# A change to a kernel

A Trainium2 kernel in raw Bass for eight cores. Each change is traced through the code before it is run; then its result is given, and at the end why.

## The inputs

From the reference program:

~~~python
kernel_name = 'mk_seq_preln_d1_jaxref_1024_7ed302'
def setup_inputs(seed: int = 0):
    np.random.seed(seed)
    _w = jnp.asarray
    def _L0_attn_setup():
        import jax, jax.numpy as jnp
        import numpy as np
        H = 16
        LN_EPS = 1e-05
        def _layernorm(x, g, b):
            mu = jnp.mean(x, axis=-1, keepdims=True)
            var = jnp.mean(jnp.square(x - mu), axis=-1, keepdims=True)
            return (x - mu) * jax.lax.rsqrt(var + LN_EPS) * g + b
        key = jax.random.key(seed)
        ks = jax.random.split(key, 4)
        B, T, D = (32, 1024, 1024)
        s = 1.0 / np.sqrt(D)
        return {'x': jax.random.normal(ks[0], (B, T, D), dtype=jnp.float32), 'ln_g': jnp.ones((D,), jnp.float32), 'ln_b': jnp.zeros((D,), jnp.float32), 'Wq': jax.random.normal(ks[1], (D, D), dtype=jnp.float32) * s, 'bq': jnp.zeros((D,), jnp.float32), 'Wk': jax.random.normal(ks[2], (D, D), dtype=jnp.float32) * s, 'bk': jnp.zeros((D,), jnp.float32), 'Wv': jax.random.normal(ks[3], (D, D), dtype=jnp.float32) * s, 'bv': jnp.zeros((D,), jnp.float32)}
    _L0_attn_in = _L0_attn_setup()
    def _L0_ffn_setup():
        import jax, jax.numpy as jnp
        import numpy as np
        DIM = 1024
        HIDDEN = 3072
        SCALE = 1.0 / 127.0
        def _dequant(w_int, dtype):
            return w_int.astype(dtype) * jnp.asarray(SCALE, dtype)
        key = jax.random.key(seed)
        k_x, k_g, k_u, k_d = jax.random.split(key, 4)
        x = jax.random.normal(k_x, (4, 2048, DIM), dtype=jnp.float32)
        w_gate = jax.random.randint(k_g, (HIDDEN, DIM), -127, 128, dtype=jnp.int32)
        w_up = jax.random.randint(k_u, (HIDDEN, DIM), -127, 128, dtype=jnp.int32)
        w_down = jax.random.randint(k_d, (DIM, HIDDEN), -127, 128, dtype=jnp.int32)
        return {'x': x, 'w_gate': w_gate, 'w_up': w_up, 'w_down': w_down}
    _L0_ffn_in = _L0_ffn_setup()
    _d = {
        "L0_attn_x": _L0_attn_in["x"],
        "L0_attn_ln_g": _L0_attn_in["ln_g"],
        "L0_attn_ln_b": _L0_attn_in["ln_b"],
        "L0_attn_Wq": _L0_attn_in["Wq"],
        "L0_attn_bq": _L0_attn_in["bq"],
        "L0_attn_Wk": _L0_attn_in["Wk"],
        "L0_attn_bk": _L0_attn_in["bk"],
        "L0_attn_Wv": _L0_attn_in["Wv"],
        "L0_attn_bv": _L0_attn_in["bv"],
        "L0_ffn_w_gate": _L0_ffn_in["w_gate"],
        "L0_ffn_w_up": _L0_ffn_in["w_up"],
        "L0_ffn_w_down": _L0_ffn_in["w_down"],
    }
    _x0 = _d["L0_attn_x"]
    _d["L0_attn_x"] = jax.random.normal(jax.random.fold_in(jax.random.key(seed), 1), (16, 2048, 1024), dtype=_x0.dtype)
    del _x0
    return _d
~~~

## The kernel

This version passes the check below. Parts that the changes do not touch are left out, as marked.

~~~python
import numpy as np
import concourse.bass as bass
import concourse.mybir as mybir
from concourse.bass_utils import run_bass_kernel_spmd
F32 = mybir.dt.float32
BF16 = mybir.dt.bfloat16
I32 = mybir.dt.int32
AF = mybir.ActivationFunctionType
AX = mybir.AxisListType
OP = mybir.AluOpType
NCORES = 8
T = 2048
D = 1024
HID = 3072
NSEQ = 2
TOK = NSEQ * T
NCH = TOK // 128
CPS = T // 128
# ... lines 19 to 27 stand in the diff
    def __init__(self, nc):
        self.nc = nc
        self.queue = {e: [] for e in self.ENGINES}
        self.count = {}
        self.handle = {}
        for name in self.SIGNAL.values():
            self._sem(name)
# ... lines 35 to 43 left out
    def op(self, eng, fn, *after, signal=True):
        if not signal:
            self.queue[eng].append((_flat(after), fn, None, 0))
            return None
        h, tok = self._bump(self.SIGNAL[eng], 1)
        self.queue[eng].append((_flat(after), fn, h, 1))
        return tok
    def dma(self, eng, sem, out, in_, *after):
        h, tok = self._bump("d_" + sem, 16)
        self.queue[eng].append((_flat(after), lambda e: e.dma_start(out=out, in_=in_), h, 16))
        return tok
# ... lines 55 to 72 left out
def _flat(tokens):
    out = []
    for t in tokens:
        if t is None:
# ... lines 77 to 79 left out
        else:
            out.append(t)
    return out
class Slots:
    def __init__(self, n):
        self.n = n
        self.free = [[] for _ in range(n)]
def build():
    nc = bass.Bass("TRN2", target_bir_lowering=False)
    def din(name, shape, dt=F32):
        return nc.dram_tensor(name, shape, dt, kind="ExternalInput").ap()
    def scratch(name, shape, dt):
        return nc.dram_tensor(name, shape, dt, kind="Internal").ap()
    x_in = din("x", [TOK, D])
    g_in = din("ln_g", [128, NDT])
    b_in = din("ln_b", [128, NDT])
    w_in = {w: din("W" + w, [NDT, 128, D]) for w in "qkv"}
# ... lines 97 to 110 stand in the diff
    s_m = scratch("s_m", [NSEQ, D], F32)
    arena = nc.alloc_sbuf_tensor("arena", [128, 207 * KB], mybir.dt.uint8)
    base = nc.lookup_mloc(arena).addr
    def A(name, shape, dt, kb):
        return nc.alloc_sbuf_tensor_at(name, shape, dt, offset=base + int(kb * KB)).ap()
    ident = A("ident_f", [128, 128], F32, 0)
    ones = A("ones", [128, 128], F32, 0.5)
    identb = A("ident_b", [128, 128], BF16, 1)
    st = A("st", [128, NCH, 12], F32, 1.25)
    st3 = A("st3", [128, NCH, 6], F32, 2.75)
# ... lines 121 to 126 left out
    bst = A("bst", [128, 2, 12], F32, 4)
    rq = A("rq", [128, 2, 16], F32, 4.25)
    mrow = A("mrow", [NDT, NSEQ, 128], F32, 4.5)
    att = A("att", [128, NSEQ, NDT, 130], F32, 8)
# ... lines 131 to 145 stand in the diff
    xt = A("xt", [128, 8, 2, NDT, 128], BF16, 128.5)
    x1 = A("x1", [128, 2, D], F32, 160.5)
    wkst = A("wkst", [128, NDT, D], F32, 84.5)
    t1 = A("t1", [128, D], F32, 168.5)
    hl1 = A("hl1", [128, 2, D], BF16, 172.5)
    bk_bc = A("bk_bc", [128, D], F32, 176.5)
    bv_bc = A("bv_bc", [128, D], F32, 180.5)
# ... lines 153 to 174 stand in the diff
    pfree = [[] for _ in range(8)]
    turn = [0]
    def next_bank():
        i = turn[0] % 4
        turn[0] += 1
        return i
    def mm(out, lhsT, rhs, start, stop, *after, signal=False):
        return P.op("tensor", lambda e: e.matmul(out, lhsT, rhs, start=start, stop=stop,
                                                 skip_group_check=True), *after, signal=signal)
    def group(pairs, *after, bank=None):
        i = next_bank() if bank is None else bank
        tok = None
        for n, (lhsT, rhs) in enumerate(pairs):
            last = n == len(pairs) - 1
            tok = mm(pb[i], lhsT, rhs, n == 0, last, *((list(after) + pfree[i]) if n == 0 else ()),
                     signal=last)
        return i, tok
    def dve(fn, *after):
        return P.op("vector", fn, *after)
    def act(fn, *after):
        return P.op("scalar", fn, *after)
    def pool(fn, *after):
        return P.op("gpsimd", fn, *after)
    xs = Slots(4)
    xtok = {}
    def load_x(c, i):
        xtok[c] = P.dma("sync", f"x{i}", xbuf(i), x_in[c * 128:(c + 1) * 128, :], xs.free[i])
    load_x(0, 0)
    c_id = P.dma("gpsimd", "c0", ident, ident_in[:, :])
# ... lines 204 to 208 left out
    def moments(src, dst, i, *after):
        a = dve(lambda e: e.bn_stats(out=bst[:, i, 0:6], in_=src[:, 0:512]), *after, bfree[i])
        b = dve(lambda e: e.bn_stats(out=bst[:, i, 6:12], in_=src[:, 512:1024]))
        g = dve(lambda e: e.bn_aggr(out=dst[:, 0:2],
                                    in_=bst[:, i, :].rearrange("p (g x) -> p g x", x=6)), a, b)
        bfree[i] = [g]
        return g
# ... lines 216 to 229 left out
    tfree = [[], []]
    hlfree = [[], []]
    def normal(src, scale, shift, j, *after):
        t, hl = tbuf[j], hlbuf[j]
        a = act(lambda e: e.activation(out=t, in_=src, func=AF.Identity, bias=shift, scale=scale),
                *after, tfree[j])
        b = dve(lambda e: e.tensor_copy(out=hl[:, 0], in_=t), a, hlfree[j])
        d = dve(lambda e: e.tensor_sub(out=hl[:, 1], in0=t, in1=hl[:, 0]), b)
        tfree[j] = [d]
        return a, d
    def turned(j, ready, dst, *after):
        hl = hlbuf[j]
        out = []
        for v in range(2):
            for k in range(NDT):
                tok = P.op("tensor", lambda e, v=v, k=k: e.transpose(
                    pbb[v][:, k * 128:(k + 1) * 128], hl[:, v, k * 128:(k + 1) * 128], identb),
                    *((ready, c_idb, pfree[6 + v]) if k == 0 else ()), signal=k == NDT - 1)
            flat = dst[:, v].rearrange("p a b -> p (a b)")
            if v == 0:
                m = act(lambda e, flat=flat, v=v: e.copy(flat, pbb[v]), tok, *after)
            else:
                m = dve(lambda e, flat=flat, v=v: e.tensor_copy(out=flat, in_=pbb[v]), tok, *after)
            pfree[6 + v] = [m]
            out.append(m)
        hlfree[j] = [tok]
        return out
# ... lines 257 to 260 left out
    def weight_pair(w, slot, k, buf, ld):
        hi = act(lambda e: e.activation(out=wsl[slot][:, 0, k, :], in_=buf, func=AF.Copy,
                                        scale=g_col[:, k:k + 1]), ld, c_g, wfree[slot])
        lo = dve(lambda e: e.scalar_tensor_tensor(out=wsl[slot][:, 1, k, :], in0=buf,
# ... lines 265 to 276 left out
    def weight_tile(w, slot, k):
        i = nst[0] % 2
        nst[0] += 1
        buf = stage[:, i, :]
# ... lines 281 to 283 left out
        stg.free[i] = [wtok[w][-1]]
    wsum = {}
    wtok = {w: [] for w in "qkv"}
    def bias_row(w, dst, src, banks=(None, None)):
        nonlocal accfree
        ld = P.dma("sync", "brow" + w, dst, src.partition_broadcast(128))
        out = []
        for h in range(2):
            hs = slice(h * 512, (h + 1) * 512)
            i, tok = group([(ones, acc[:, hs])], c_ones, wsum[w], bank=banks[h])
            m = dve(lambda e, i=i, hs=hs: e.tensor_add(out=dst[:, hs], in0=dst[:, hs], in1=pb[i]),
                    tok, ld)
            pfree[i] = [m]
            out.append(m)
        accfree = [tok]
        return out
    def bias_col(w):
        nonlocal accfree
        ld = P.dma("sync", "bqc", bq_in_col, bq_in[:, :])
        i = next_bank()
        for k in range(NDT):
            tok = mm(pb[i][:, k:k + 1], acc[:, k * 128:(k + 1) * 128], ones[:, 0:1], True, True,
                     *((wsum[w], pfree[i]) if k == 0 else ()), signal=k == NDT - 1)
        m = dve(lambda e: e.tensor_add(out=bq_col, in0=bq_in_col, in1=pb[i][:, 0:NDT]), tok, ld)
        pfree[i] = [m]
        accfree = [tok]
        return m
    def project(w, slot, tile, h, *after, bank=None):
        hs = slice(h * 512, (h + 1) * 512)
        pairs = []
        for k in range(NDT):
# ... lines 315 to 327 stand in the diff
    xstore = {}
    xready = {}
    kfree = [[], []]
    kstore = {}
# ... lines 332 to 335 left out
    def prep_a(c):
        sready[c] = stats(c, c % 4)
    def prep_b(c):
        s = st[:, c, :]
        a, nready[c] = normal(xbuf(c % 4), s[:, 7:8], s[:, 9:10], c % 2, sready[c][0])
        xs.free[c % 4] = [a]
    def prep_c(c):
        i = c % 8
        xready[c] = turned(c % 2, nready[c], xt[:, i], xts.free[i])
        xstore[c] = P.dma("gpsimd", f"xst{i}", s_xT[c],
                          xt[:, i].rearrange("p v a b -> p (v a b)"), xready[c])
    def max_done(s):
        out = []
        for h in range(2):
            i = next_bank()
            for j in range(4):
                k = 4 * h + j
                tok = P.op("tensor", lambda e, i=i, j=j, k=k: e.transpose(
                    pb[i][:, j * 128:(j + 1) * 128], kmax[:, s, k * 128:(k + 1) * 128], ident),
                    *((kmtok[s], c_id, pfree[i]) if j == 0 else ()), signal=j == 3)
            m = dve(lambda e, i=i, h=h: e.tensor_reduce(
                out=mcol[:, s, 4 * h:4 * h + 4], in_=pb[i].rearrange("p (a b) -> p a b", b=128),
                axis=AX.X, op=OP.max), tok)
# ... lines 359 to 364 left out
        pfree[i] = [m]
# ... lines 366 to 378 left out
    first = [next_bank(), next_bank()]
    for k in range(NDT):
# ... lines 381 to 385 left out
        for h in range(2):
            for n, (a, b) in enumerate(((0, 0), (0, 1), (1, 0))):
                tok = mm(pb[first[h]], xt[:, 0, a, k, :], wsl[0][:, b, k, h * 512:(h + 1) * 512],
                         k == 0 and n == 0, k == NDT - 1 and n == 2,
                         *((wtok["k"][k], xready[0]) if n == 0 else ()),
                         signal=k == NDT - 1 and n == 2)
# ... lines 392 to 408 left out
    klast = None
    for c in range(NCH):
# ... lines 411 to 416 left out
        ev = []
        for h in range(2):
            hs = slice(h * 512, (h + 1) * 512)
            pi, tok = early[c][h] if c in early else project("k", 0, xt[:, i], h, xready[c])
# ... lines 421 to 426 left out
        xts.free[i] = [tok, xstore[c]]
        klast = tok
# ... lines 429 to 444 left out
    kls = Slots(3)
    for i in range(3):
        kls.free[i] = []
    klk = {}
# ... lines 449 to 452 left out
    ekready = {}
    vready = {}
    attready = {}
    def load_k(c):
        i = c % 3
        klk[c] = P.dma("sync", f"kl{i}", kl[:, i, :], s_k[c * 128:(c + 1) * 128, :], kstore[c], kls.free[i])
# ... lines 459 to 468 left out
        kls.free[i] = [b]
# ... lines 470 to 473 left out
        ekready[c] = (b, estok)
    def attend(c):
        s, j = c // CPS, c % 2
        b0 = 4 + 2 * s
        for p in range(NDT):
            tok = mm(pb[b0 + p // 4][:, (p % 4) * 128:(p % 4 + 1) * 128],
# ... lines 480 to 482 left out
                     signal=p == NDT - 1)
# ... lines 484 to 488 left out
    def sums_done(s):
        nonlocal esfree
        i = next_bank()
        for p in range(NDT):
            tok = mm(pb[i][:, p:p + 1], esum[:, p * 128:(p + 1) * 128], ones[:, 0:1], True, True,
                     *((estok, c_ones, pfree[i]) if p == 0 else ()), signal=p == NDT - 1)
        esfree = [tok]
        r = dve(lambda e: e.reciprocal(out=rk[:, s, :], in_=pb[i][:, 0:NDT]), tok)
        pfree[i] = [r]
        rkready[s] = r
    def attend_done(s, last):
# ... lines 500 to 502 left out
        for n in range(2):
            for q in range(2):
                ps = slice(64 * q, 64 * q + 64)
                m = dve(lambda e, n=n, q=q, ps=ps: e.tensor_tensor(
                    out=att[ps, s, 4 * n:4 * n + 4, 64 * q:64 * q + 64],
                    in0=pb[b0 + n][ps, :].rearrange("p (a b) -> p a b", b=128)[:, :, 64 * q:64 * q + 64],
                    in1=rk[ps, s, 4 * n:4 * n + 4].unsqueeze(2).to_broadcast([64, 4, 64]),
                    op=OP.mult), r, last, c_att)
                out.append(m)
            pfree[b0 + n] = [out[-2], out[-1]]
        attready[s] = out
    for c in range(4):
        load_xt(32 + c, c)
# ... lines 516 to 521 stand in the diff
        if c + 4 < NCH:
            load_xt(32 + c + 4, c + 4)
        if c + 2 < NCH:
            load_k(c + 2)
        ev = []
        for h in range(2):
            hs = slice(h * 512, (h + 1) * 512)
            pi, tok = project("v", 1, xt[:, i], h, xready[c])
            m = dve(lambda e, pi=pi, hs=hs, c=c: e.tensor_add(
                out=vs[:, c % 2, hs], in0=pb[pi], in1=bv_bc[:, hs]), tok, c_bv, vfree[c % 2])
            pfree[pi] = [m]
            ev.append(m)
            if h == 0 and c > 0:
                attend(c - 1)
            if h == 0 and (c + 1) % CPS == 0:
                sums_done(c // CPS)
            if h == 0 and c + 1 < NCH:
                exps(c + 1)
        vready[c] = ev
        xts.free[i] = [tok]
        if 1 <= c <= NDT:
# ... lines 543 to 590 stand in the diff
        src = pb[b][:, 0:130 * m_].rearrange("p (a b) -> p a b", b=130)
        a = dve(lambda e: e.reciprocal(out=r.rearrange("p (a b) -> p a b", b=2), in_=src[:, :, 128:130]), tok)
        m = dve(lambda e: e.tensor_tensor(
            out=yt[:, 384 * n:384 * n + 128 * m_].rearrange("p (a l) -> p a l", l=64),
            in0=src[:, :, 0:128].rearrange("p a (h l) -> p a h l", l=64),
            in1=r.rearrange("p (a b) -> p a b", b=2).unsqueeze(3).to_broadcast([128, m_, 2, 64]),
            op=OP.mult), a, ytfree)
        pfree[b] = [m]
# ... lines 599 to 651 stand in the diff
            pairs = []
            for d in range(NDT):
                for a, v in ((0, 0), (0, 1), (1, 0)):
                    pairs.append((wsl[0][:, a, d, es], xt[:, s0:s0 + 4, v, d, :]))
            pi, tok = group(pairs, wtok["q"][-1], [xready[4 * b + j] for j in range(4)])
            i = nq % 3
            nq += 1
            m = act(lambda e, pi=pi, i=i, k=k: e.activation(out=qs[:, i, :], in_=pb[pi], func=AF.Exp,
                                                            bias=bq_col[:, k:k + 1]), tok, c_bq, qfree[i])
# ... lines 661 to 758 stand in the diff
    return nc
_NC_CACHE = {}
def kernel(**inputs):
    def arr(name, dt=np.float32):
        return np.asarray(inputs[name], dtype=dt)
    x = np.ascontiguousarray(arr("L0_attn_x"))
    B = x.shape[0]
    per = B // NCORES
    if "main" not in _NC_CACHE:
        _NC_CACHE["main"] = build()
    nc = _NC_CACHE["main"]
    def cols(v):
# ... lines 771 to 779 stand in the diff
        "Wq": wt("L0_attn_Wq"),
        "Wk": wt("L0_attn_Wk"),
        "Wv": wt("L0_attn_Wv"),
# ... lines 783 to 790 stand in the diff
    for c in range(NCORES):
        m = dict(common)
        m["x"] = np.ascontiguousarray(x[c * per:(c + 1) * per].reshape(per * x.shape[1], x.shape[2]))
        in_maps.append(m)
    res = run_bass_kernel_spmd(nc, in_maps, core_ids=list(range(NCORES)))
    out = np.concatenate([np.asarray(r["out"]) for r in res.results], axis=0)
    return out.reshape(B, x.shape[1], x.shape[2])
~~~

## The check

Each version is built for the chip and then run in the instruction-level simulator with its race detector on. The run must end, and the outputs must be finite and agree with the reference within bounds. A version can fail by a data race, a semaphore race, a deadlock, NaN or inf, wrong values, a read of memory that it has not written, or a refusal by the build. The simulator fills memory that was never written with NaN and refuses most reads of bytes that still belong to an earlier tile.

## Change 1, to the kernel above

~~~diff
--- before.py
+++ after.py
@@ -19,9 +19,22 @@
 NDT = D // 128
 NHC = HID // 128
 NBLK = TOK // 512
+NPAIR = NHC // 2
+NSB = TOK // 1024
 EPS = 1e-5
 QS = 1.0 / 127.0
 KB = 1024
+SEQ = (3, 2, 1, 5, 4, 7, 6)
+BANK = {3: "P", 2: "Q", 1: "R", 5: "P", 4: "Q", 7: "R", 6: "T"}
+ASUM = {1: (11, 22, OP.add), 2: (21, 22, OP.add), 5: (11, 12, OP.add),
+        6: (21, 11, OP.subtract), 7: (12, 22, OP.subtract)}
+BSUM = {1: (11, 22, OP.add), 3: (12, 22, OP.subtract), 4: (21, 11, OP.subtract),
+        6: (11, 12, OP.add), 7: (21, 22, OP.add)}
+APLAIN = {3: 11, 4: 22}
+BPLAIN = {2: 11, 5: 22}
+APLACE = {1: 0, 2: 1, 5: 2, 6: 3, 7: 4, 3: 5, 4: 6}
+BPLACE = {1: 0, 3: 1, 4: 2, 6: 3, 7: 4, 2: 5, 5: 6}
+WBLOCK = {11: 5, 22: 6, 12: 7, 21: 8}
 class Prog:
     ENGINES = ("sync", "gpsimd", "vector", "scalar", "tensor")
     SIGNAL = {"tensor": "te", "vector": "dv", "scalar": "ac", "gpsimd": "po"}
@@ -97,14 +110,15 @@
     bq_in = din("bq", [128, NDT])
     bk_in = din("bk", [D])
     bv_in = din("bv", [D])
-    wgu_in = din("wgu", [NHC, 128, 2 * D], I32)
-    wd_in = din("wd", [128, NHC * D], I32)
+    wgu_in = din("wgu", [NPAIR, 2, 128, 4 * 512], I32)
+    wd_in = din("wd", [NPAIR, 128, 4 * 512], I32)
     ident_in = din("ident", [128, 128])
     out_hbm = nc.dram_tensor("out", [TOK, D], F32, kind="ExternalOutput").ap()
-    s_wgu = scratch("s_wgu", [NHC, 128, 2 * D], BF16)
-    s_wd = scratch("s_wd", [128, NHC * D], BF16)
+    s_wgu = scratch("s_wgu", [NPAIR, 2, 128, 7 * 512], BF16)
+    s_wd = scratch("s_wd", [7, 128, NPAIR, 512], BF16)
     s_xT = scratch("s_xT", [NCH, 128, 2 * D], BF16)
-    s_hT = scratch("s_hT", [NCH, 128, 2 * D], BF16)
+    s_n = scratch("s_n", [NSB, 7, 4, 128, D], BF16)
+    s_g = scratch("s_g", [NCH // 2, 7, 128, NPAIR, 256], BF16)
     s_k = scratch("s_k", [TOK, D], F32)
     s_qT = scratch("s_qT", [NDT, 128, TOK], F32)
     s_h = scratch("s_h", [TOK, D], F32)
@@ -131,15 +145,19 @@
     x0 = A("x0", [128, 2, D], F32, 16.5)
     t0 = A("t0", [128, D], F32, 24.5)
     hl0 = A("hl0", [128, 2, D], BF16, 28.5)
-    ht = A("ht", [128, 2, NDT, 128], BF16, 32.5)
-    qc = A("qc", [128, 2, NDT, 128], F32, 36.5)
-    rb = A("rb", [128, D], F32, 44.5)
-    yt = A("yt", [128, D], F32, 48.5)
     kst = A("kst", [128, 2, D], F32, 32.5)
     kmax = A("kmax", [128, NSEQ, D], F32, 40.5)
     ek = A("ek", [128, 2, D], F32, 32.5)
     vs = A("vs", [128, 2, D], F32, 40.5)
     esum = A("esum", [128, D], F32, 48.5)
+    qc = A("qc", [128, 2, NDT, 128], F32, 24.5)
+    rb = A("rb", [128, D], F32, 32.5)
+    yt = A("yt", [128, D], F32, 36.5)
+    ty = A("ty", [128, D], F32, 40.5)
+    nb = A("nb", [128, 4, 512], F32, 44.5)
+    nsum = A("nsum", [128, 2, 512], F32, 116.5)
+    npr = A("npr", [128, 2, 2, 512], BF16, 120.5)
+    wb = [A(f"wb{i}", [128, 9, 512], BF16, kb) for i, kb in enumerate((160.5, 169.5, 16.5))]
     wsl = [A(f"w{i}", [128, 2, NDT, D], BF16, 52.5 + 32 * i) for i in range(2)]
     stage = A("stage", [128, 2, D], F32, 116.5)
     acc = A("acc", [128, D], F32, 124.5)
@@ -153,22 +171,21 @@
     m_bc = A("m_bc", [128, NSEQ, D], F32, 184.5)
     kl = A("kl", [128, 3, D], F32, 192.5)
     qs = A("qs", [128, 3, 512], F32, 192.5)
-    wd_a = A("wd_a", [128, 16, D], BF16, 52.5)
-    ring = A("ring", [128, 6, 2, NDT, 128], BF16, 84.5)
-    ost = A("ost", [128, 2, 512], F32, 108.5)
-    h1 = A("h1", [128, 2, D], F32, 112.5)
-    h_b = A("h_b", [128, 4, 2, 512], BF16, 120.5)
-    h_a = A("h_a", [128, 16, 2, 512], BF16, 128.5)
-    hx = A("hx", [128, 4, 2, NDT, 128], BF16, 160.5)
-    wd_b = A("wd_b", [128, 8, D], BF16, 176.5)
-    h_c = A("h_c", [128, 4, 2, 512], BF16, 192.5)
-    gt = A("gt", [128, 3, 512], F32, 200.5)
+    nx = [A(f"nx{i}", [128, 4, 2, 4, 128], BF16, 160.5 + 8 * i if i < 4 else 84.5 + 8 * (i - 4))
+          for i in range(7)]
+    ring = [A(f"ring{i}", [128, 7, 4, 128], BF16, kb) for i, kb in enumerate((108.5, 198.5, 52.5, 59.5))]
+    hf = A("hf", [128, 9, 512], F32, 66.5)
+    ho = A("ho", [128, 7, 4, 2, 128], BF16, 128.5)
+    ps = A("ps", [128, 2, 3, 512], F32, 142.5)
+    gt = [A(f"gt{i}", [128, 512], F32, kb) for i, kb in enumerate((124.5, 126.5, 154.5, 156.5))]
+    wdn = [A(f"wdn{i}", [128, NPAIR, 512], BF16, kb)
+           for i, kb in enumerate((16.5, 28.5, 40.5, 160.5, 172.5, 84.5, 96.5))]
+    hring = [A(f"hr{i}", [128, NPAIR, 2, 128], BF16, kb)
+             for i, kb in enumerate((108.5, 198.5, 116.5, 52.5, 58.5, 64.5, 70.5))]
+    h1 = [A(f"h1{i}", [128, 2, D], F32, kb) for i, kb in enumerate((184.5, 76.5))]
+    ost = A("ost", [128, 4, 512], F32, 128.5)
     def xbuf(i):
         return x0[:, i, :] if i < 2 else x1[:, i - 2, :]
-    def hid(hc):
-        return h_a[:, hc] if hc < 16 else (h_b[:, hc - 16] if hc < 20 else h_c[:, hc - 20])
-    def wdown(hc):
-        return wd_a[:, hc] if hc < 16 else wd_b[:, hc - 16]
     pb = [nc.alloc_psum_tensor(f"pb{i}", [128, 512], F32).ap() for i in range(8)]
     pbb = [pb[6 + v].bitcast(BF16) for v in range(2)]
     P = Prog(nc)
@@ -315,13 +332,33 @@
             for a, b in ((0, 0), (0, 1), (1, 0)):
                 pairs.append((tile[:, a, k, :], wsl[slot][:, b, k, hs]))
         return group(pairs, wtok[w][-1], *after, bank=bank)
-    cast = []
-    def cast_piece(n):
-        if n < NHC:
-            cast.append(P.dma("gpsimd", "cast", s_wgu[n], wgu_in[n]))
-        elif n < NHC + 12:
-            s = slice((n - NHC) * 2 * D, (n - NHC + 1) * 2 * D)
-            cast.append(P.dma("gpsimd", "cast", s_wd[:, s], wd_in[:, s]))
+    wbs = Slots(3)
+    wbl = {}
+    wbsum = {}
+    wgu_st = {}
+    wd_st = {}
+    NPIECE = 3 * NPAIR
+    def piece_load(n):
+        i = n % 3
+        src = wgu_in[n // 2, n % 2] if n < 2 * NPAIR else wd_in[n - 2 * NPAIR]
+        wbl[n] = P.dma("gpsimd", f"wb{i}", wb[i][:, 5:9, :].rearrange("p a b -> p (a b)"), src, wbs.free[i])
+    def piece_sum(n):
+        buf = wb[n % 3]
+        sums, place = (ASUM, APLACE) if n < 2 * NPAIR else (BSUM, BPLACE)
+        wbsum[n] = [dve(lambda e, m=m, a=a, b=b, op=op: e.tensor_tensor(
+            out=buf[:, place[m], :], in0=buf[:, WBLOCK[a], :], in1=buf[:, WBLOCK[b], :], op=op),
+            wbl[n], wbs.free[n % 3]) for m, (a, b, op) in sums.items()]
+    def piece_store(n):
+        i = n % 3
+        if n < 2 * NPAIR:
+            t = P.dma("sync", f"wbs{i}", s_wgu[n // 2, n % 2], wb[i][:, 0:7, :].rearrange("p a b -> p (a b)"),
+                      wbsum[n])
+            wgu_st[n] = t
+        else:
+            t = P.dma("sync", f"wbs{i}", s_wd[:, :, n - 2 * NPAIR, :].transpose([1, 0, 2]), wb[i][:, 0:7, :],
+                      wbsum[n])
+            wd_st[n - 2 * NPAIR] = t
+        wbs.free[i] = [t]
     sready = {}
     nready = {}
     xts = Slots(8)
@@ -516,6 +553,10 @@
     for c in range(2):
         load_k(c)
     exps(0)
+    kend = [klast, kfree[0], kfree[1], tfree, hlfree, ev, xs.free]
+    for i in range(3):
+        wbs.free[i] = kend
+    piece_load(0)
     c_bq = None
     for c in range(NCH):
         i = c % 8
@@ -543,48 +584,56 @@
             weight_tile("q", 0, c - 1)
         if c == NDT + 1:
             c_bq = bias_col("q")
-        if c % 2 == 0:
-            cast_piece(c)
-            cast_piece(c + 1)
+        for n in range(max(c, 2 * c - 28), max(c + 1, 2 * c - 26)):
+            if n + 1 < NPIECE:
+                piece_load(n + 1)
+            piece_sum(n)
+            if n > 0:
+                piece_store(n - 1)
+    piece_store(NPIECE - 1)
     attend(NCH - 1)
     vlast = tok
-    cast_piece(32)
-    cast_piece(33)
-    cast_piece(34)
-    cast_piece(35)
+    klast3 = list(kls.free[0]) + list(kls.free[1]) + list(kls.free[2])
+    vend = [vlast, vready[NCH - 1], klast3]
     qstore = {}
     hstore = {}
-    htstore = {}
     qcs = Slots(2)
     qcl = {}
     rbfree = []
     ytfree = []
-    htfree = []
+    tyfree = []
+    nbfree = []
     rbtok = {}
     yparts = {}
-    hready = {}
-    n3 = {}
-    first_y = [True]
-    def y_load(c):
-        nonlocal rbfree
-        i = c % 2
-        extra = [attready[1], ekready[NCH - 1][1]] if first_y[0] else []
-        first_y[0] = False
-        load_x(c, i)
+    yorder = [8 * b + 4 * h + j for b in range(NSB) for j in range(4) for h in range(2)]
+    ystart = [attready[1], ekready[NCH - 1][1], vend, wbs.free]
+    ysl = {c: n % 2 for n, c in enumerate(yorder)}
+    nstore = {}
+    nbtok = {}
+    nsfree = [[ystart], [ystart]]
+    npfree = [[ystart], [ystart]]
+    nread = []
+    def y_fetch(c):
+        i = ysl[c]
+        extra = ystart if c in yorder[:2] else []
+        xtok[c] = P.dma("sync", f"x{i}", x0[:, i, :], x_in[c * 128:(c + 1) * 128, :], xs.free[i], extra)
         qcl[c] = P.dma("sync", f"qc{i}", qc[:, i], s_qT[:, :, c * 128:(c + 1) * 128].transpose([1, 0, 2]),
                        [qstore[(k, c // 4)] for k in range(NDT)], qcs.free[i], extra)
-        rbtok[c] = act(lambda e: e.activation(out=rb, in_=xbuf(i), func=AF.Identity,
+    def y_base(c):
+        nonlocal rbfree
+        i = ysl[c]
+        rbtok[c] = act(lambda e: e.activation(out=rb, in_=x0[:, i, :], func=AF.Identity,
                                               bias=st[:, c, 8:9], scale=st[:, c, 10:11]),
-                       xtok[c], sready[c], rbfree, extra)
+                       xtok[c], sready[c], rbfree, ystart if c == yorder[0] else [])
         xs.free[i] = [rbtok[c]]
         yparts[c] = []
     def y_part(c, n):
         nonlocal ytfree
-        s, i = c // CPS, c % 2
-        b = 4 + n % 2
-        ps = range(3 * n, min(3 * n + 3, NDT))
-        m_ = len(ps)
-        for j, p in enumerate(ps):
+        s, i = c // CPS, ysl[c]
+        b = 6 + n % 2
+        heads = range(3 * n, min(3 * n + 3, NDT))
+        m_ = len(heads)
+        for j, p in enumerate(heads):
             tok = mm(pb[b][:, j * 130:(j + 1) * 130], qc[:, i, p, :], att[:, s, p, :], j == 0, True,
                      *((qcl[c], attready[s], pfree[b]) if j == 0 else ()), signal=j == m_ - 1)
         r = rq[:, n % 2, 0:2 * m_]
@@ -599,53 +648,128 @@
         yparts[c].append(m)
         if n == 2:
             qcs.free[i] = [tok]
+    ytok = {}
     def y_sum(c):
-        nonlocal ytfree, rbfree
+        nonlocal ytfree
         m = pool(lambda e: e.tensor_add(out=rb, in0=rb, in1=yt), yparts[c], rbtok[c])
         ytfree = [m]
-        hready[c] = m
+        ytok[c] = m
         hstore[c] = P.dma("gpsimd", "hst", s_h[c * 128:(c + 1) * 128, :], rb, m)
+    def y_var(c):
+        s = st3[:, c, :]
+        g = moments(rb, s, ysl[c], ytok[c])
+        ytok[c] = dve(lambda e: e.tensor_scalar_add(out=s[:, 2:3], in0=s[:, 1:2], scalar1=EPS), g)
+    def y_root(c):
+        s = st3[:, c, :]
+        ytok[c] = act(lambda e: e.activation(out=s[:, 3:4], in_=s[:, 2:3], func=AF.Sqrt), ytok[c])
+    def y_scale(c):
+        s = st3[:, c, :]
+        q = dve(lambda e: e.reciprocal(out=s[:, 4:5], in_=s[:, 3:4]), ytok[c])
+        ytok[c] = dve(lambda e: e.tensor_scalar(out=s[:, 5:6], in0=s[:, 4:5], scalar1=s[:, 0:1],
+                                                scalar2=-1.0, op0=OP.mult, op1=OP.mult), q)
     def y_norm(c):
         nonlocal rbfree
         s = st3[:, c, :]
-        g = moments(rb, s, c % 2, hready[c])
-        v = dve(lambda e: e.tensor_scalar_add(out=s[:, 2:3], in0=s[:, 1:2], scalar1=EPS), g)
-        r = act(lambda e: e.activation(out=s[:, 3:4], in_=s[:, 2:3], func=AF.Sqrt), v)
-        q = dve(lambda e: e.reciprocal(out=s[:, 4:5], in_=s[:, 3:4]), r)
-        n = dve(lambda e: e.tensor_scalar(out=s[:, 5:6], in0=s[:, 4:5], scalar1=s[:, 0:1], scalar2=-1.0,
-                                          op0=OP.mult, op1=OP.mult), q)
-        a, n3[c] = normal(rb, s[:, 4:5], s[:, 5:6], 0, n)
+        a = act(lambda e: e.activation(out=ty, in_=rb, func=AF.Identity, bias=s[:, 5:6], scale=s[:, 4:5]),
+                ytok[c], tyfree)
+        ytok[c] = a
         rbfree = [a, hstore[c]]
     def y_turn(c):
-        nonlocal htfree
-        ev = turned(0, n3[c], ht, htfree)
-        htstore[c] = P.dma("gpsimd", "htst", s_hT[c], ht.rearrange("p v a b -> p (v a b)"), ev)
-        htfree = [htstore[c]]
-    def y_steps(c):
-        def four():
-            y_sum(c)
-            y_norm(c)
-        def five():
-            if c + 1 < NCH:
-                y_load(c + 1)
-        return [lambda: y_part(c, 0), lambda: y_part(c, 1), lambda: y_part(c, 2), four, five,
-                lambda: y_turn(c)]
-    qfree = [[klk[NCH - 3 + i]] for i in range(3)]
-    for i in range(3):
-        qfree[i] = list(kls.free[0]) + list(kls.free[1]) + list(kls.free[2])
+        nonlocal tyfree
+        toks = []
+        for h in range(2):
+            for k in range(4):
+                tok = P.op("tensor", lambda e, h=h, k=k: e.transpose(
+                    pb[6 + h][:, k * 128:(k + 1) * 128], ty[:, (4 * h + k) * 128:(4 * h + k + 1) * 128], ident),
+                    *((ytok[c], c_id, pfree[6 + h]) if k == 0 else ()), signal=k == 3)
+            toks.append(tok)
+        tyfree = [tok]
+        ytok[c] = toks
+    def y_blocks(c):
+        half = c % 8 // 4
+        for h in range(2):
+            m = act(lambda e, h=h: e.copy(nb[:, 2 * half + h, :], pb[6 + h]), ytok[c][h], nbfree)
+            pfree[6 + h] = [m]
+            nbtok[(half, h)] = m
+    nblock = {11: 0, 21: 1, 12: 2, 22: 3}
+    def y_product(b, j, n):
+        nonlocal nbfree, nread
+        i = n % 2
+        if n < 7:
+            m = SEQ[n]
+            ready = list(nbtok.values())
+            if m in BSUM:
+                x, y, op = BSUM[m]
+                src = nsum[:, i, :]
+                ready = dve(lambda e: e.tensor_tensor(out=src, in0=nb[:, nblock[x], :],
+                                                      in1=nb[:, nblock[y], :], op=op), ready, nsfree[i])
+            else:
+                src = nb[:, nblock[BPLAIN[m]], :]
+            hi = act(lambda e: e.copy(npr[:, i, 0, :], src), ready, npfree[i])
+            nread.append((src, hi, ready))
+        if n > 0:
+            whole, hi, ready = nread.pop(0)
+            k = (n - 1) % 2
+            lo = dve(lambda e: e.tensor_sub(out=npr[:, k, 1, :], in0=whole, in1=npr[:, k, 0, :]), hi, ready,
+                     npfree[k])
+            nsfree[k] = [lo, hi]
+            nstore[(b, n - 1, j)] = P.dma("gpsimd", f"npr{k}", s_n[b, n - 1, j],
+                                          npr[:, k].rearrange("p v t -> p (v t)"), lo)
+            npfree[k] = [nstore[(b, n - 1, j)]]
+            nbfree = [lo, hi]
+    def y_steps(b):
+        out = []
+        for n, c in enumerate(yorder[8 * b:8 * b + 8]):
+            g = 8 * b + n
+            nxt = yorder[g + 1] if g + 1 < NCH else None
+            def begin(c=c, nxt=nxt):
+                if nxt is not None:
+                    y_fetch(nxt)
+                y_part(c, 0)
+            def norm(c=c, nxt=nxt):
+                y_norm(c)
+                if nxt is not None:
+                    y_base(nxt)
+            out += [begin, lambda c=c: y_part(c, 1), lambda c=c: y_part(c, 2), lambda c=c: y_sum(c),
+                    lambda c=c: y_var(c), lambda c=c: y_root(c), lambda c=c: y_scale(c), norm,
+                    lambda c=c: y_turn(c), lambda c=c: y_blocks(c)]
+            if n % 2 == 1:
+                out += [lambda j=n // 2, m=m: y_product(b, j, m) for m in range(8)]
+        return out
+    class Steps:
+        def __init__(self, steps, calls):
+            self.steps, self.calls, self.done, self.turn = steps, calls, 0, 0
+        def __call__(self):
+            self.turn += 1
+            upto = min(len(self.steps), len(self.steps) * self.turn // self.calls)
+            while self.done < upto:
+                self.steps[self.done]()
+                self.done += 1
+    rfree = [[vend], [vend], [], []]
+    rld = {}
+    def load_ring(n):
+        i = n % 4
+        k = n % (2 * NPAIR)
+        rld[n] = P.dma("sync", f"ring{i}", ring[i].rearrange("p m a b -> p (m a b)"), s_wgu[k // 2, k % 2],
+                       wgu_st[k], rfree[i])
+    nxfree = [[vend, wbs.free] for _ in range(7)]
+    nxld = {}
+    def load_nx(b, n):
+        nxld[(b, n)] = P.dma("sync", f"nx{n}", nx[n].rearrange("p j v a t -> p j (v a t)"),
+                             s_n[b, n].transpose([1, 0, 2]), [nstore[(b, n, j)] for j in range(4)], nxfree[n])
+    qfree = [[klast3] for _ in range(3)]
     nq = 0
     def load_q_block(b):
         for j in range(4):
             load_xt(64 + 4 * b + j, 4 * b + j)
     load_q_block(0)
     load_q_block(1)
-    steps = []
+    fill = None
     for b in range(NBLK):
-        if b == 4:
-            y_load(0)
-            for c in range(4):
-                f = y_steps(c)
-                steps += [f[0], f[1], f[2], f[3], f[4], None, f[5], None]
+        if b == 2:
+            y_fetch(yorder[0])
+            y_base(yorder[0])
+            fill = Steps(y_steps(0), 44)
         s0 = 4 * (b % 2)
         for k in range(NDT):
             es = slice(k * 128, (k + 1) * 128)
@@ -661,98 +785,210 @@
             pfree[pi] = [m]
             qstore[(k, b)] = P.dma("gpsimd", f"qst{i}", s_qT[k, :, b * 512:(b + 1) * 512], qs[:, i, :], m)
             qfree[i] = [qstore[(k, b)]]
-            if steps:
-                f = steps.pop(0)
-                if f is not None:
-                    f()
+            if fill:
+                fill()
         for j in range(4):
             xts.free[s0 + j] = [tok]
         if b + 2 < NBLK:
             load_q_block(b + 2)
     qlast = tok
-    wlast = cast[-1]
-    rfree = [[vlast] for _ in range(6)]
-    rld = {}
-    def load_ring(n):
-        i = n % 6
-        rld[n] = P.dma("sync", f"ring{i}", ring[:, i].rearrange("p g a b -> p (g a b)"), s_wgu[n % NHC],
-                       wlast, rfree[i])
-    hxfree = []
-    hxld = {}
-    def load_hx(b):
-        hxld[b] = [P.dma("sync", f"hx{j}", hx[:, j].rearrange("p v a b -> p (v a b)"), s_hT[4 * b + j],
-                         htstore[4 * b + j], hxfree) for j in range(4)]
-    for n in range(6):
-        load_ring(n)
-    load_hx(0)
-    steps = [f for c in range(4, NCH) for f in y_steps(c)]
-    wdl = [P.dma("sync", "wda", wd_a.rearrange("p a b -> p (a b)"), s_wd[:, 0:16 * D], wlast, qlast),
-           P.dma("sync", "wdb", wd_b.rearrange("p a b -> p (a b)"), s_wd[:, 16 * D:], wlast)]
+    rfree[2] = [qlast]
+    rfree[3] = [qlast]
+    load_ring(0)
+    load_ring(1)
+    for n in range(7):
+        load_nx(0, n)
+    load_ring(2)
+    load_ring(3)
+    bank6 = [0]
+    psfree = [[qlast, qfree], [qlast, qfree]]
+    nset = [0]
+    def strassen(pairs_of, after_of, use12, use21, use11, use22, step):
+        k = nset[0] % 2
+        nset[0] += 1
+        s3, s2, s1 = ps[:, k, 0, :], ps[:, k, 1, :], ps[:, k, 2, :]
+        free = psfree[k]
+        bank, tok, kept = {}, {}, {}
+        for m in SEQ:
+            r = BANK[m]
+            first = r not in bank
+            if first:
+                bank[r] = bank6[0] % 6
+                bank6[0] += 1
+            i = bank[r]
+            pairs = pairs_of(m)
+            for n, (lhsT, rhs) in enumerate(pairs):
+                last = n == len(pairs) - 1
+                t = mm(pb[i], lhsT, rhs, first and n == 0, last,
+                       *((after_of(m), pfree[i] if first else kept[r]) if n == 0 else ()), signal=last)
+            tok[m] = t
+            if m == 3:
+                kept[r] = act(lambda e, i=i: e.copy(s3, pb[i]), t, free)
+            elif m == 2:
+                kept[r] = act(lambda e, i=i: e.copy(s2, pb[i]), t, free)
+                diff = pool(lambda e: e.tensor_sub(out=s3, in0=s3, in1=s2), kept["P"], kept["Q"])
+            elif m == 1:
+                kept[r] = act(lambda e, i=i: e.copy(s1, pb[i]), t, free)
+                both = pool(lambda e: e.tensor_add(out=s1, in0=s1, in1=s3), kept["R"], diff)
+            elif m == 5:
+                p_read = use12(i, t)
+            elif m == 4:
+                a = dve(lambda e, i=i: e.tensor_add(out=s2, in0=pb[i], in1=s3), t, diff)
+                q_read = use21(i, [t, a])
+                b = dve(lambda e, j=bank["P"]: e.tensor_sub(out=s2, in0=s2, in1=pb[j]), a, tok[5], p_read)
+                pfree[bank["P"]] = [p_read, b]
+                pfree[i] = [q_read, a]
+            elif m == 7:
+                c = dve(lambda e, i=i: e.tensor_add(out=s2, in0=pb[i], in1=s2), t, b)
+                pfree[i] = [c]
+                u11 = use11(s2, c)
+            else:
+                c = dve(lambda e, i=i: e.tensor_add(out=s1, in0=pb[i], in1=s1), t, both)
+                pfree[i] = [c]
+                u22 = use22(s1, c)
+            step(m, t)
+        psfree[k] = [u11, u22, a, both]
+    hblock = {11: 0, 12: 1, 21: 2, 22: 3}
+    hffree = [[] for _ in range(9)]
+    hofree = [[] for _ in range(7)]
+    gtfree = [[qfree], [qfree], [qfree], [qfree]]
+    gstore = {}
+    lastmm = [None]
+    wdl = {}
+    hld = {}
+    hrfree = [[] for _ in range(7)]
+    def load_down(n, *after):
+        wdl[n] = P.dma("sync", f"wdn{n}", wdn[n].rearrange("p a b -> p (a b)"),
+                       s_wd[BPLACE[SEQ[n]]].rearrange("p a b -> p (a b)"), list(wd_st.values()), *after)
+    def load_hr(n):
+        j, k = divmod(n, 7)
+        hld[n] = P.dma("sync", f"hr{n % 7}", hring[n % 7].rearrange("p a v t -> p (a v t)"),
+                       s_g[j, k].rearrange("p a b -> p (a b)"),
+                       [gstore[(j // 4, p, k)] for p in range(NPAIR)], hrfree[n % 7])
+    for b in range(NSB):
+        fill = Steps(y_steps(b + 1), 150) if b + 1 < NSB else None
+        if b == NSB - 1:
+            yend = [nsfree, npfree, nbfree, tyfree, ytfree, rbfree, qcs.free, xs.free]
+            for n in range(3):
+                load_down(n, yend)
+            hrfree[2] = yend
+        for p in range(NPAIR):
+            n = (b * NPAIR + p) * 2
+            gtok = {}
+            htok = {}
+            def operands(n):
+                return lambda m: [(ring[n % 4][:, APLACE[m], k, :], nx[SEQ.index(m)][:, :, v, k, :])
+                                  for k in range(4) for v in range(2)]
+            def silu(q, t, src, *after):
+                gtok[q] = act(lambda e: e.activation(out=gt[q], in_=src, func=AF.Silu, scale=QS), t, gtfree[q],
+                              *after)
+                return gtok[q]
+            def gated(q, t, src):
+                htok[q] = dve(lambda e: e.scalar_tensor_tensor(
+                    out=hf[:, q, :], in0=src, scalar=QS, in1=gt[q], op0=OP.mult, op1=OP.mult),
+                    t, gtok[q], hffree[q])
+                gtfree[q] = [htok[q]]
+                return htok[q]
+            def step(m, t):
+                lastmm[0] = t
+                if fill:
+                    fill()
+                if p == NPAIR - 1 and step.u == 1:
+                    nxfree[SEQ.index(m)] = [t]
+                    if b + 1 < NSB:
+                        load_nx(b + 1, SEQ.index(m))
+            for u, use in enumerate((silu, gated)):
+                step.u = u
+                strassen(operands(n + u), lambda m, n=n + u: (rld[n], nxld[(b, SEQ.index(m))]),
+                         lambda i, t: use(2, t, pb[i]), lambda i, t: use(1, t, pb[i]),
+                         lambda src, t: use(0, t, src), lambda src, t: use(3, t, src), step)
+                rfree[(n + u) % 4] = [lastmm[0]]
+                if n + u + 4 < 2 * NPAIR * NSB:
+                    load_ring(n + u + 4)
+            reads = {q: [] for q in range(4)}
+            for k, m in enumerate(SEQ):
+                if m in ASUM:
+                    x, y, op = ASUM[m]
+                    x, y = hblock[x], hblock[y]
+                    q = 4 + list(ASUM).index(m)
+                    src = hf[:, q, :]
+                    ready = pool(lambda e, src=src, x=x, y=y, op=op: e.tensor_tensor(
+                        out=src, in0=hf[:, x, :], in1=hf[:, y, :], op=op), htok[x], htok[y], hffree[q])
+                    reads[x].append(ready)
+                    reads[y].append(ready)
+                else:
+                    q = hblock[APLAIN[m]]
+                    src = hf[:, q, :]
+                    ready = htok[q]
+                src = src.rearrange("p (j t) -> p j t", t=128)
+                hi = act(lambda e, src=src, k=k: e.copy(ho[:, k, :, 0, :], src), ready, hofree[k])
+                lo = dve(lambda e, src=src, k=k: e.tensor_sub(out=ho[:, k, :, 1, :], in0=src,
+                                                              in1=ho[:, k, :, 0, :]), hi, ready, hofree[k])
+                if q >= 4:
+                    hffree[q] = [lo]
+                else:
+                    reads[q].append(lo)
+                gstore[(b, p, k)] = P.dma(
+                    "gpsimd", f"ho{k}", s_g[4 * b:4 * b + 4, k, :, p, :].transpose([1, 0, 2]),
+                    ho[:, k].rearrange("p j v t -> p j (v t)"), lo)
+                hofree[k] = [gstore[(b, p, k)]]
+            for q in range(4):
+                hffree[q] = reads[q]
+    hend = [lastmm[0], hffree, hofree, gtfree, psfree]
+    hrfree[0] = [rfree[0]]
+    hrfree[1] = [rfree[1]]
+    for i in range(3, 7):
+        hrfree[i] = hend
     h1s = Slots(2)
+    h1s.free = [hend, hend]
     h1ld = {}
-    def load_h1(c):
-        i = c % 2
-        h1ld[c] = P.dma("sync", f"h1{i}", h1[:, i, :], s_h[c * 128:(c + 1) * 128, :], hstore[c], h1s.free[i])
-    gfree = [[], [], []]
-    hfree = [qlast, qfree[0], qfree[1], qfree[2]]
-    ofree = [[], []]
+    ofree = [hend, hend, hend, hend]
     outs = []
-    for b in range(NBLK):
-        hready_b = {}
-        for hc in range(NHC):
-            n = b * NHC + hc
-            gi = n % 3
-            banks = []
-            for u in range(2):
-                pairs = []
-                for k in range(NDT):
-                    for v in range(2):
-                        pairs.append((ring[:, n % 6, u, k, :], hx[:, :, v, k, :]))
-                banks.append(group(pairs, rld[n], hxld[b]))
-                if u == 0:
-                    sg = act(lambda e, gi=gi, i=banks[0][0]: e.activation(
-                        out=gt[:, gi, :], in_=pb[i], func=AF.Silu, scale=QS), banks[0][1], gfree[gi])
-                    pfree[banks[0][0]] = [sg]
-            rfree[n % 6] = [banks[1][1]]
-            mu = dve(lambda e, gi=gi, i=banks[1][0]: e.scalar_tensor_tensor(
-                out=gt[:, gi, :], in0=pb[i], scalar=QS, in1=gt[:, gi, :], op0=OP.mult, op1=OP.mult),
-                banks[1][1], sg)
-            pfree[banks[1][0]] = [mu]
-            dst = hid(hc)
-            hi = act(lambda e, gi=gi, dst=dst: e.copy(dst[:, 0], gt[:, gi, :]), mu, hfree)
-            lo = dve(lambda e, gi=gi, dst=dst: e.tensor_sub(out=dst[:, 1], in0=gt[:, gi, :], in1=dst[:, 0]), hi)
-            gfree[gi] = [lo]
-            hready_b[hc] = lo
-            if n + 6 < NBLK * NHC:
-                load_ring(n + 6)
-            if steps:
-                steps.pop(0)()
-        hxfree = [banks[1][1]]
-        if b == 0:
-            load_h1(0)
-            load_h1(1)
-        if b + 1 < NBLK:
-            load_hx(b + 1)
-        for tc in range(4):
-            c = 4 * b + tc
-            for half in range(2):
-                hs = slice(half * 512, (half + 1) * 512)
-                pairs = []
-                for hc in range(NHC):
-                    for v in range(2):
-                        pairs.append((hid(hc)[:, v, tc * 128:(tc + 1) * 128], wdown(hc)[:, hs]))
-                pi, tok = group(pairs, [hready_b[hc] for hc in range(NHC)], wdl)
-                m = dve(lambda e, pi=pi, half=half, c=c, hs=hs: e.scalar_tensor_tensor(
-                    out=ost[:, half, :], in0=pb[pi], scalar=QS, in1=h1[:, c % 2, hs],
-                    op0=OP.mult, op1=OP.add), tok, h1ld[c], ofree[half])
-                pfree[pi] = [m]
-                o = P.dma("gpsimd", f"out{half}", out_hbm[c * 128:(c + 1) * 128, hs], ost[:, half, :], m)
-                ofree[half] = [o]
-                outs.append(o)
-            h1s.free[c % 2] = [m]
-            if c + 2 < NCH:
-                load_h1(c + 2)
-        hfree = [tok]
+    def load_h1(j):
+        i = j % 2
+        for h in range(2):
+            c = 8 * (j // 4) + 4 * h + j % 4
+            h1ld[(j, h)] = P.dma("sync", f"h1{i}{h}", h1[i][:, h, :], s_h[c * 128:(c + 1) * 128, :],
+                                 hstore[c], h1s.free[i])
+    for n in range(3):
+        load_hr(n)
+    load_down(3, hend)
+    load_hr(3)
+    load_down(4, hend)
+    load_hr(4)
+    load_down(5, hend)
+    load_hr(5)
+    load_down(6, hend)
+    load_hr(6)
+    load_h1(0)
+    load_h1(1)
+    for j in range(NCH // 2):
+        last = []
+        def write(q, t, src, j=j):
+            h, w = q // 2, q % 2
+            c = 8 * (j // 4) + 4 * h + j % 4
+            ws = slice(w * 512, (w + 1) * 512)
+            m = dve(lambda e: e.scalar_tensor_tensor(out=ost[:, q, :], in0=src, scalar=QS,
+                                                     in1=h1[j % 2][:, h, ws], op0=OP.mult, op1=OP.add),
+                    t, h1ld[(j, h)], ofree[q])
+            o = P.dma("gpsimd", f"out{q}", out_hbm[c * 128:(c + 1) * 128, ws], ost[:, q, :], m)
+            ofree[q] = [o]
+            outs.append(o)
+            last.append(m)
+            return m
+        def step(m, t, j=j):
+            n = 7 * j + SEQ.index(m)
+            hrfree[n % 7] = [t]
+            if n + 7 < 7 * (NCH // 2):
+                load_hr(n + 7)
+        strassen(lambda m, j=j: [(hring[SEQ.index(m)][:, p, v, :], wdn[SEQ.index(m)][:, p, :])
+                                 for p in range(NPAIR) for v in range(2)],
+                 lambda m, j=j: (hld[7 * j + SEQ.index(m)], wdl[SEQ.index(m)]),
+                 lambda i, t: write(1, t, pb[i]), lambda i, t: write(2, t, pb[i]),
+                 lambda src, t: write(0, t, src), lambda src, t: write(3, t, src), step)
+        h1s.free[j % 2] = last
+        if j + 2 < NCH // 2:
+            load_h1(j + 2)
     P.op("sync", lambda e: e.nop(), outs, signal=False)
     with nc.Block() as block:
         P.emit(block)
@@ -771,9 +1007,12 @@
         return np.ascontiguousarray(v.reshape(NDT, 128).T)
     def wt(name):
         return np.ascontiguousarray(arr(name).T).reshape(NDT, 128, D)
-    gu = np.stack([arr("L0_ffn_w_gate", np.int32), arr("L0_ffn_w_up", np.int32)])
-    gu = gu.reshape(2, NHC, 128, NDT, 128).transpose(1, 4, 0, 3, 2)
-    wd = arr("L0_ffn_w_down", np.int32).reshape(D, NHC, 128).transpose(2, 1, 0)
+    def blocks(w):
+        w = w.reshape(2, NPAIR, 128, 2, 4, 128).transpose(0, 3, 1, 5, 4, 2)
+        return np.stack([w[0, 0], w[1, 1], w[0, 1], w[1, 0]], axis=2)
+    gu = np.stack([blocks(arr("L0_ffn_w_gate", np.int32)), blocks(arr("L0_ffn_w_up", np.int32))], axis=1)
+    wd = arr("L0_ffn_w_down", np.int32).T.reshape(2, NPAIR, 128, 2, 512)
+    wd = np.stack([wd[0, :, :, 0], wd[1, :, :, 1], wd[0, :, :, 1], wd[1, :, :, 0]], axis=2)
     common = {
         "ln_g": cols(arr("L0_attn_ln_g")),
         "ln_b": cols(arr("L0_attn_ln_b")),
@@ -783,8 +1022,8 @@
         "bq": cols(arr("L0_attn_bq")),
         "bk": arr("L0_attn_bk"),
         "bv": arr("L0_attn_bv"),
-        "wgu": np.ascontiguousarray(gu).reshape(NHC, 128, 2 * D),
-        "wd": np.ascontiguousarray(wd).reshape(128, NHC * D),
+        "wgu": np.ascontiguousarray(gu).reshape(NPAIR, 2, 128, 4 * 512),
+        "wd": np.ascontiguousarray(wd).reshape(NPAIR, 128, 4 * 512),
         "ident": np.eye(128, dtype=np.float32),
     }
     in_maps = []
~~~

### Trace

1. Hunks in order.
- Constants: `NPAIR` = 12, `NSB` = 4, and the Strassen tables `SEQ`, `BANK`, `ASUM`, `BSUM`, `APLACE`, `BPLACE`, `WBLOCK`.
- DRAM: `wgu_in` and `wd_in` are reshaped. `s_wgu` and `s_wd` hold seven blocks, and `s_n` and `s_g` replace `s_hT`.
- SBUF: `qc`, `rb` and `yt` move. `ty`, `nb`, `nsum`, `npr`, `wb` are new.
- SBUF: lists `nx`, `ring`, `gt`, `wdn`, `hring`, `h1`, plus `hf`, `ho`, `ps`, `ost`.
- `cast_piece` becomes `piece_load`, `piece_sum`, `piece_store`, with semaphores `wb{i}` and `wbs{i}`.
- `kend` and `piece_load(0)` are added before the V loop.
- The V loop runs the pieces. The y steps are rewritten on banks 6/7 with `yorder` and semaphores `npr{k}`.
- The Q loop starts y work at `b == 2`.
- `strassen` runs on banks 0–5, with new gate/up and down loops.
- The host packs the weights in blocks.

2. Space. The highest ends are `ring1` at 198.5+7 KiB, `hr1` at 198.5+6 and `kl` at 192.5+12. The largest is 205.5·1024 = 210,432 bytes against the arena's 211,968, so it fits.

3. Piece loop. c=0..28 gives n=c. c=29 gives 30,31 from `range(30,32)`, c=30 gives 32,33 and c=31 gives 34,35. At c=28 the range is `range(max(28,28), max(29,30))` = 28,29. This corrects the first sentence: c=0..27 give n=c, and c=28 gives two. All 36 = `NPIECE` pieces are covered. `piece_load(n+1)` reuses the slot of piece n−2, whose store was traced at trip n−1 and sits in `wbs.free`. The int32-to-bf16 cast is issued on gpsimd, which the Trainium skill (DMA: Bandwidth & Descriptors) names as the only casting queue. Sums reach 254 in magnitude, which bf16 holds exactly.

4. `wb` aliasing. `wb0` and `wb1` (160.5–178.5) cover `x1`, `t1`, `hl1` and half of `bk_bc`. `wb2` (16.5–25.5) covers `x0` and part of `t0`. `kend` carries `xs.free`, `tfree`, `hlfree`, `kfree` and `klast`. The `ev` in `kend` is the K loop's last list, since the V loop rebinds it only afterwards. The readers of `bk_bc` are in left-out lines. `bv_bc` begins at 180.5, clear of `wb1`.

5. Can y work start at `b == 2`? `yorder` begins 0,4,1,5,2,6,3,7, so `qstore` blocks 0 and 1 are needed, and both exist. There are 8·10+4·8 = 112 steps over 44 of the 48 calls, so all finish by b=7, k=3. `nstore[(0,n,j)]` therefore exists before `load_nx(0,n)`. Later, `fill` gets 12·2·7 = 168 calls against 150, and the load hook at p=11, u=1 (calls 162–168) follows them. The first two fetches and the first `y_base` wait `ystart`. The later writers of `yt`, `ty` and `nb` descend from those tokens through `qcl`, `rbtok` and `ytok`.

6. Banks 6/7 in `y_part`. For sequence 1, `attend` used `b0` = 6, and `attend_done` sets `pfree[b0 + n]` in left-out call lines. n=0 uses bank 6, n=1 bank 7, n=2 bank 6 again after `pfree[6] = [m]`. `y_turn` waits `pfree[6 + h]`, and `y_blocks` resets it to the act copy. Each bank alternates writer and single reader with a token between them.

7. `y_product` lifetimes. Is `nb` overwritten while still read? `nbfree = [lo, hi]` ends as the pair for n−1=6. Vector-engine queues are strict FIFO per the Trainium skill (PSUM — Partial Sum Buffer), so the last `lo` follows the earlier sums and subtractions, and the last `hi`, which `y_blocks` also waits, follows the earlier act reads. The sum at n writes `nsum[:, n%2]` after `nsfree`, set at step n−1 for item n−2. `hi` waits `npfree[i]`, the store of item n−2. Each `npr{k}` semaphore has one DMA in flight. For half 1, `y_blocks` waits the same `nbfree`, and `ready` takes all four `nbtok`.

8. Algebra. Bank P holds M3, then M3+M5 = C12. Bank Q holds M2, then M2+M4 = C21. Bank R holds M1, then M1+M7, and T holds M6. `s3` = M3−M2 and `s1` = M1+M3−M2, so adding M6 gives C22. `s2` = (M2+M4)+(M3−M2) − (M3+M5) = M4−M5, and adding M1+M7 gives C11. In the gate stage A is weights (hidden half, d half) and B is (d half, token half). `nb` index is 2·half+h with h the d half, so `nblock` 21→1 and 12→2 match. `use12` → gt[2] (hidden 1, token 2), and `hblock` 21→2 (token 2, hidden 1) matches as the down A operand. `write(1)` for C12 is token half 0, columns 512+, which is correct. The host order 11,22,12,21 matches `WBLOCK` 5..8, with 11 and 22 on places 5 and 6 for both plain tables. `s_n` and `s_g` are indexed by `SEQ` position on both sides.

9. Accumulation. A reused bank starts without `start`, after `kept[r]`, the act copy. No `start` touches that bank in between, so the written bits stay set and the products add. On bank Q at m=4, `a` on dve is followed by `use21(i, [t, a])`, which serialises act after dve. On bank P, `b` waits `p_read`. Calls take four banks each: 0–3, then 4,5,0,1, each after `pfree`.

10. `ps` reuse. Write `a` into `s2` waits `diff`, the pool read of `s2`, and transitively the act write. `both` and `a` both only read `s3`. `psfree[k] = [u11, u22, a, both]` guards the next act copies. `ps`, `ho` and `gt2/3` alias `xt` (128.5–160.5), and `qlast` reaches them through `psfree` and the act chain. `gt0/1` alias `acc`, last read by `bias_col`, which `qfree` follows through `c_bq`.

11. Other aliases.
- `nx0/1` over `wb` wait `wbs.free`. `nx2` (176.5–184.5) and `nx4–6`, `ring0` over `wsl[1]` wait `vend`.
- `nx3` (184.5–192.5) covers `m_bc`, read in `exps`. `klast3` covers that only through the left-out lines defining `b`.
- `ring1` (198.5) covers `kl` slots 1–2, clear of `qs` (ending at 198.5), and waits `vend`.
- `ring2/3` and `hf` cover `wsl[0]`, after `qlast`.
- `nsum` and `npr` cover `stage`, after `ystart`. `vready[31]` follows the dve weight reads by queue order.
- `wdn0–2` (16.5–52.5) and `hr2` wait `yend`. `xs.free[2:]` is old and harmless. `rq` lies below.
- `hend` covers `wdn3–6`, `hr3–6`, `h1` and `ost`. `hr0/1` wait `rfree[0/1]`.

12. `hf` reuse. `gated` waits `hffree[q]`, which lists pool sums and the `lo` of plain blocks, and each `lo` waits `hi`. The pool sums wait `hffree[4+]` = `lo`. Each `ho{k}` has one store in flight.

13. Sync-queue cycle? `load_down(0..2)` at b=3 waits `yend`, whose work was issued during b=2 and needs only earlier sync loads. `load_hr(0)` waits `gstore` of block 0. `load_nx` waits stores traced earlier. Every wait names a token created before it in program order, so no cycle forms. Stores on `hst` stay serial through `rbfree`. A wait on `wgu_st[k]` names an exact count on `wbs{i}`, where store n+3 depends on store n through its load.

14. Weighing. No certain fault appears in the printed lines. Precision: the operands are exact integer sums and hi/lo pairs with fp32 accumulation, so Strassen cancellation costs little. The riskiest new access is the accumulation into a bank already read by act, closed by `pfree[i] if first else kept[r]`. Next is `nx3` over `m_bc`, which rests on `klast3`. A race in an alias that depends on unseen lines remains the main possible failure. The forecast is a pass.

Verdict before the run: it passes the check (chance of passing: 62 in 100).

### Result

The version passed the check.

## Why change 1 passed

A near version failed with a data race:

~~~text
PsumBankConflict: PSUM bank conflict (core 0): DVE READ(pb1) and the earlier Activation READ(pb1) both use PSUM bank 1, partitions 0-31, and nothing orders them: the earlier instruction is Activation instruction #292 and engine DVE is only synchronized with Activation instructions through #289.
Prior Instruction I-10851 : ACT Activation out=[dt.float32@gt1_105_set:[[512, 128], [1, 512]]] in=[dt.float32@pb1_set:[[512, 128], [1, 512]], 0, 0.007874015748031496, 0] func=ActivationFunctionType.Silu  update:S[ac]++1
[cut]
~~~

From that version to this one:

~~~diff
--- before.py
+++ after.py
@@ -834,7 +834,7 @@
                 p_read = use12(i, t)
             elif m == 4:
-                q_read = use21(i, t)
                 a = dve(lambda e, i=i: e.tensor_add(out=s2, in0=pb[i], in1=s3), t, diff)
-                b = dve(lambda e, j=bank["P"]: e.tensor_sub(out=s2, in0=s2, in1=pb[j]), a, tok[5])
+                q_read = use21(i, [t, a])
+                b = dve(lambda e, j=bank["P"]: e.tensor_sub(out=s2, in0=s2, in1=pb[j]), a, tok[5], p_read)
                 pfree[bank["P"]] = [p_read, b]
                 pfree[i] = [q_read, a]
~~~

The place most easily broken is inside `strassen`, where banks P and Q each have two readers after their second product (the earlier act copy is ordered by `kept[r]`). In the `silu` pass one reader is ScalarE and the other is VectorE. The Trainium skill (PSUM — Partial Sum Buffer) states the rule: two engines on one bank × quadrant at once collide, reads against reads included. The message applies the same rule.

Two waits keep it right. `q_read = use21(i, [t, a])` holds the activation on bank Q until the DVE add `a` completes. The added `p_read` in `b`'s waits holds the DVE subtraction on bank P until `use12` completes.

The near version had `q_read = use21(i, t)`, and `a` waited only on `t, diff`. Both readers were released by the same matmul token, with nothing between them. The message names the activation: `Silu` into `gt1` from `pb1`. `use21` writes `gt[1]`, and the first call gives P bank 0 and Q bank 1. The unnamed DVE read is therefore likely `a`.

The missing `p_read` leaves the same gap on bank P; the message does not report it, and no version lacking only that wait is shown. In the `gated` and `write` passes both readers are on VectorE, so no engine pair arises. The simulator pass says nothing about a run on the chip.

The trace in hindsight. Step 9 decided it, quoting both `use21(i, [t, a])` and `b` waiting on `p_read`. Step 14 ranked `kept[r]` as riskiest, while the near failure lay in the first of those two waits, that of `use21` on `a`.

Step 6 is false in "writer and single reader": `y_part` reads its bank twice, by `reciprocal` and `tensor_tensor`, both on VectorE, with `m` waiting on `a`.

Step 11 omits that `nx2` (176.5–184.5) also overlaps `wb1` by 2 KiB; `nxfree` holds `wbs.free` for all seven buffers.

Steps 4, 6 and 11 rested on left-out lines (`bk_bc` readers, the `attend_done` calls, `klast3`), and steps 7 and 11 on queue order. The pass settles those aliases for the simulator only.

To carry over. When a change gives one PSUM bank × quadrant both a ScalarE reader and a VectorE reader, check that one is ordered after the other, for example by a wait on its token or, as with `kept[r]`, through a matmul that waited on it; a shared wait on the matmul that both read does not by itself order the two reads.
